# A change to a kernel

A Trainium2 kernel in raw Bass. Each change is traced through the code before it is run; then its result is given, and at the end why.

## The inputs

From the reference program:

~~~python
kernel_name = 'mk_seq_preln_d2_jaxref_r8_5d52ce'
~~~

The reference program's inputs, by name, type and shape:

~~~text
L0_attn_x: float32 [2, 512, 512]
L0_attn_wq: float32 [512, 512]
L0_attn_bq: float32 [512]
L0_attn_wk: float32 [512, 128]
L0_attn_bk: float32 [128]
L0_attn_wv: float32 [512, 128]
L0_attn_bv: float32 [128]
L0_ffn_w1: float32 [1376, 512]
L0_ffn_w2: float32 [1376, 512]
L0_ffn_w3: float32 [512, 1376]
L1_attn_W_in: float32 [2048, 512]
L1_attn_conv_w: float32 [1024, 4]
L1_attn_conv_b: float32 [1024]
L1_attn_Wx: float32 [64, 1024]
L1_attn_dt_ln_w: float32 [32]
L1_attn_b_ln_w: float32 [16]
L1_attn_c_ln_w: float32 [16]
L1_attn_Wdt: float32 [1024, 32]
L1_attn_dt_bias: float32 [1024]
L1_attn_A: float32 [1024, 16]
L1_attn_D_param: float32 [1024]
L1_attn_W_out: float32 [512, 1024]
L1_ffn_base_w: float32 [512, 512]
L1_ffn_base_b: float32 [512]
L1_ffn_A: float32 [64, 512]
L1_ffn_B: float32 [16, 512, 64]
L1_ffn_router_w: float32 [16, 512]
~~~

## The kernel

This version passes the check below. Parts that the changes do not touch are left out, as marked.

~~~python
import itertools
import math
from contextlib import ExitStack
import numpy as np
import concourse.bass as bass
from concourse import mybir
F32 = mybir.dt.float32
BF16 = mybir.dt.bfloat16
U32 = mybir.dt.uint32
ALU = mybir.AluOpType
ACT = mybir.ActivationFunctionType
AXX = mybir.AxisListType.X
P = 128
NB, S, E = 2, 512, 512
NT = NB * S // P
TS_ = S // P
# ... lines 17 to 24 left out
KROWS = PARTS * HD
HF = 1376
NH = -(-HF // P)
BLK = 64
EDGES_N = 15
W12, W3 = range(2)
PAIRS = [tuple(range(p, min(p + 2, NH))) for p in range(0, NH, 2)]
EARLY = [(W12, 0), (W3, 0), (W3, 1)]
LATE = [(W12, h) for h in range(1, NH)] + [(W3, k) for k in range(2, len(PAIRS))]
# ... lines 34 to 43 left out
TURN = [sum(v % 2 == u % 2 for v, _ in ORDER[:t]) for t, (u, i) in enumerate(ORDER)]
# ... lines 45 to 50 left out
def plan():
    step, turn, copies, gate_up, part = 1.55, 2.8, 3.5, 7.8, 0.97
    at_, pe = {}, 0.0
    after = lambda us: math.ceil(us / step)
# ... lines 55 to 72 left out
W3_BEFORE = {h: sum(len(PAIRS[k]) for m, k in LATE[:LATE.index((W12, h))] if m == W3) + 2 * min(h, 2) for h in range(1, NH)}
DI, NS, RK, KC = 1024, 16, 32, 4
DC = DI // P
SP_ = 80
NK = DC * NB
PER = NS // 2
NQ = NK * PER
BQ_ = DC * PER
POOL_P = (3, 7)
BY_POOL = [q for q in range(NQ) if q % PER in POOL_P]
RANK = [sum(p % PER not in POOL_P for p in range(q)) for q in range(NQ + 1)]
# ... lines 84 to 107 stand in the diff
WO_FROM, WO_STEP = (70, 145, 197, 236), (11, 11, 10, 5)
WO_AT = {}
for g, t in WO_TILES:
    for i, c in enumerate(WO_GROUPS[g][1]):
        WO_AT.setdefault(WO_FROM[g] + WO_STEP[g] * t + i, []).append((g, t, c))
ADD_AT = {}
for g, t in WO_TILES:
    ADD_AT.setdefault((WO_FROM[g] + WO_STEP[g] * t + len(WO_GROUPS[g][1]) + 1) // 2, []).append(TS_ * g + t)
NADD = len(WO_TILES) + TS_
NE, RR = 16, 64
LC = RR + NE
NF4 = np.array([-1.0, -0.6961928009986877, -0.5250730514526367, -0.39491748809814453, -0.28444138169288635,
# ... lines 120 to 140 left out
SIGNS = sign_args()
CONSTS = {}
def constants():
    at, parts = 0, []
    def put(name, a):
        nonlocal at
        full = np.zeros((P, a.shape[1]), np.float32)
        full[:a.shape[0]] = a
        CONSTS[name] = (at, a.shape[1])
        parts.append(full)
        at += a.shape[1]
    p = np.arange(P)
    put("ident", np.eye(P, dtype=np.float32))
    mean = np.zeros((SP_, SP_), np.float32)
# ... lines 155 to 164 stand in the diff
        t = f(ang).astype(np.float32)
        t = np.concatenate([t, t], 1).reshape(TS_, P, HD).transpose(1, 0, 2).reshape(P, TS_ * HD)
        put(name, t)
    put("iota", np.tile(np.arange(NE, dtype=np.float32), (P, 1)))
    put("edge_bias", np.tile(np.array([c for _, c in SIGNS], np.float32), (P, 1)))
    put("eps", np.full((P, 1), 1e-6, np.float32))
    put("one", np.ones((P, 1), np.float32))
    put("mhalf", np.full((P, 4), -0.5, np.float32))
    return np.concatenate(parts, 1)
CONST = constants()
def build(nc, x, cst, wqkv, bqkv, w1, w2, w3, w_in, conv, wx, lnw, wdt, acol, w_out, base_w, base_b, lora_a, lora_b, out):
    ctx = ExitStack()
    with ctx:
        sem = lambda name: ctx.enter_context(nc.semaphore(name))
        arena = ctx.enter_context(nc.sbuf_tensor("arena", [P, 53200], F32))
        psum = ctx.enter_context(nc.psum_tensor("psum", [P, 8 * BANK], F32))
        def at(off, n, rows=P):
            return arena[0:rows, off:off + n]
        def at16(off, n, rows=P):
            return arena[0:rows, off:off + n // 2].bitcast(BF16)
        def bank(b, n=1, rows=P):
            return psum[0:rows, b * BANK:(b + n) * BANK]
        X = at(0, NT * E).rearrange("p (i e) -> p i e", e=E)
        XNT = at(4096, EC * NB * S).rearrange("p (c t) -> p c t", c=EC)
        NCST = CONST.shape[1]
        C = at(8192, NCST)
        const = lambda name, rows=P: C[0:rows, CONSTS[name][0]:CONSTS[name][0] + CONSTS[name][1]]
        assert NCST <= 1408
        small = 9600
# ... lines 194 to 231 left out
        DQ = at(o, 2 * 2 * E).rearrange("p (k w e) -> p k w e", k=2, w=2); o += 4 * E
# ... lines 233 to 235 left out
        EACC = [at(39976, 2 * BANK), at(R0 + 11008, 2 * BANK)]
# ... lines 237 to 243 left out
        ETERM = at(o, 4 * BANK).rearrange("p (k n) -> p k n", k=2); o += 4 * BANK
        AM = at(o, RING * 4 * 16).rearrange("p (k q n) -> p k q n", k=RING, q=4); o += RING * 64
        assert o <= 53200, o
        U = at(R0, DC * NB * S).rearrange("p (b c t) -> p b c t", b=NB, c=DC)
        BR = at(R0 + 8192, NS * S).rearrange("p (n t) -> p n t", n=NS)
        CR = at(R0 + 16384, NS * S).rearrange("p (n t) -> p n t", n=NS)
        o = R0 + 24576
        DB = at(o, 4 * S).rearrange("p (k n t) -> p k n t", k=2, n=2); o += 4 * S
        CV = at(o, 2 * S).rearrange("p (k t) -> p k t", k=2)
        G = [at(o, 2 * S), at(o + 2 * S, 2 * S), at(39460, 2 * S)]; o += 4 * S
        assert o <= 39460
        GN = len(G)
# ... lines 256 to 266 stand in the diff
        HF_ = at(46504, HN * 2 * S).rearrange("p (k t) -> p k t", k=HN)
        DBP = at(49576, 2 * S).rearrange("p (n t) -> p n t", n=2)
        WU = at(46504, EC * DI).rearrange("p (c n) -> p c n", c=EC)
        WX = at(50600, DC * SP_).rearrange("p (c n) -> p c n", c=DC)
        GT = at(50600, S)
# ... lines 272 to 279 stand in the diff
        BF = at(R0, NE * RR * E // P).rearrange("p (c n) -> p c n", c=NE * RR // P)
        o = R0 + 8192
        BW = at(o, EC * E).rearrange("p (c n) -> p c n", c=EC); o += EC * E
        LA = at(o, EC * LC).rearrange("p (c n) -> p c n", c=EC); o += EC * LC
# ... lines 284 to 297 left out
        ld_x = [sem("ld_x0"), sem("ld_x1")]
        ld_const, ld_qkv, ld_w3, ld_scan, ld_wo, ld_moe = (
            sem(n) for n in ("ld_const", "ld_qkv", "ld_w3", "ld_scan", "ld_wo", "ld_moe"))
        ld_w12 = [sem("ld_w12_%d" % k) for k in range(4)]
        init_done = sem("init_done")
        ln_var, ln_rstd, ln_xn, ln_tr, ln_ev = (sem(n) for n in ("ln_var", "ln_rstd", "ln_xn", "ln_tr", "ln_ev"))
        qkv_done, rope_read, rope_done, v_done = (sem(n) for n in ("qkv_done", "rope_read", "rope_done", "v_done"))
        sk_ready, sk_tr, qt_ev = (sem(n) for n in ("sk_ready", "sk_tr", "qt_ev"))
        max_ps, max_read, ms_ready, mt_tr, mt_ev, ld_rows = (
            sem(n) for n in ("max_ps", "max_read", "ms_ready", "mt_tr", "mt_ev", "ld_rows"))
        st_ps, exp_done, pv_done, os_ev, et_tr, et_used, x_attn = (
            sem(n) for n in ("st_ps", "exp_done", "pv_done", "os_ev", "et_tr", "et_used", "x_attn"))
        am_done, w3_v, e_term, e_add, w3_dq, w3_tr, w3_ev, mark_done = (
            sem(n) for n in ("am_done", "w3_v", "e_term", "e_add", "w3_dq", "w3_tr", "w3_ev", "mark_done"))
        edge_done = [sem("edge_done_a"), sem("edge_done_b")]
        nf_v, dq_done, dq_tr, dq_ev, gu_ps, silu_done, ht_done, y_ps, x_ffn = (
            sem(n) for n in ("nf_v", "dq_done", "dq_tr", "dq_ev", "gu_ps", "silu_done", "ht_done", "y_ps", "x_ffn"))
# ... lines 315 to 323 stand in the diff
        dbp_done, da_done, dbu_done, scan_done, g_done, ysum, y_done = (
            sem(n) for n in ("dbp_done", "da_done", "dbu_done", "scan_done", "g_done", "ysum", "y_done"))
        abs_done = sem("abs_done")
        wo_ps, x_scan = sem("wo_ps"), sem("x_scan")
        lg_ps, lg_ev, lg_sub, lg_exp, route_done, z_done, z_tr, z_ev, out_ps, out_done, st_out = (
            sem(n) for n in ("lg_ps", "lg_ev", "lg_sub", "lg_exp", "route_done", "z_done", "z_tr", "z_ev", "out_ps",
                             "out_done", "st_out"))
        bias_done = sem("bias_done")
        dve_step, act_step, pool_step = sem("dve_step"), sem("act_step"), sem("pool_step")
        ROWS_LD = 2 * REP * 16
        class Steps:
            def __init__(self, eng, s):
                self.eng, self.s, self.n = eng, s, 0
            def step(self, ins):
                self.n += 1
                ins.then_inc(self.s, 1)
                return self.n
            def wait(self, n=None):
                self.eng.wait_ge(self.s, self.n if n is None else n)
        block = ctx.enter_context(nc.Block())
        V, A, G_, T = nc.vector, nc.scalar, nc.gpsimd, nc.tensor
# ... lines 345 to 365 left out
        def _(sp):
            xv = x.rearrange("(i p) e -> p i e", p=P)
            sp.dma_start(X[:, 0:TS_, :], xv[:, 0:TS_, :]).then_inc(ld_x[0], 16)
            sp.dma_start(C, cst).then_inc(ld_const, 16)
            sp.dma_start(WQ, wqkv.rearrange("(c p) n -> p c n", p=P)).then_inc(ld_qkv, 16)
            sp.dma_start(BQ, bqkv.broadcast_to([P, 768])).then_inc(ld_qkv, 16)
            sp.dma_start(X[:, TS_:NT, :], xv[:, TS_:NT, :]).then_inc(ld_x[1], 16)
            def load_w12(h):
                n = ht_rows(h)
                sp.dma_start(WR[0:n, h % RING, 0, :], w1[h * P:h * P + n, :]).then_inc(ld_w12[h % RING], 16)
                sp.dma_start(WR[0:n, h % RING, 1, :], w2[h * P:h * P + n, :]).then_inc(ld_w12[h % RING], 16)
# ... lines 377 to 381 left out
            for g in range(NG):
                sp.wait_ge(mt_ev, g + 1)
                for m in range(2):
                    for j in range(REP):
                        sp.dma_start(QT[KROWS + m:KROWS + m + 1, g % 4, j, :],
                                     MTS[REP * m + j:REP * m + j + 1, g % 2, :]).then_inc(ld_rows, 16)
            for h in range(RING, NH):
                sp.wait_ge(dq_done, 2 * (h - RING + 1))
                load_w12(h)
            sp.wait_ge(dq_done, 2 * NH)
            wi = w_in.rearrange("(c p) n -> p c n", p=P)
            sp.dma_start(WU, wi[:, :, 0:DI]).then_inc(ld_wu, 16)
            sp.dma_start(CP, conv.rearrange("(c p) n -> p c n", p=P)).then_inc(ld_scan, 16)
            sp.dma_start(WX, wx.rearrange("(c p) n -> p c n", p=P)).then_inc(ld_scan, 16)
            sp.dma_start(LW, lnw).then_inc(ld_scan, 16)
            sp.dma_start(WD, wdt).then_inc(ld_scan, 16)
# ... lines 398 to 410 stand in the diff
                    sp.dma_start(WO, wo[:, 4:8, :]).then_inc(ld_wo, 16)
                if k == 13:
                    sp.wait_ge(wo_ps, 2 * TS_)
                    sp.dma_start(WO, wo[:, 0:4, :]).then_inc(ld_wo, 16)
                    sp.dma_start(BF, lora_b.rearrange("(c p) n -> p c n", p=P)).then_inc(ld_moe, 16)
            sp.wait_ge(wo_ps, 3 * TS_)
            sp.dma_start(WO, wo[:, 4:8, :]).then_inc(ld_wo, 16)
            sp.wait_ge(dbu_done, RANK[NQ])
            sp.wait_ge(dbp_done, len(BY_POOL))
            sp.dma_start(BW, base_w.rearrange("(c p) n -> p c n", p=P)).then_inc(ld_moe, 16)
            sp.dma_start(LA, lora_a.rearrange("(c p) n -> p c n", p=P)).then_inc(ld_moe, 16)
            sp.dma_start(BB, base_b.broadcast_to([P, E])).then_inc(ld_moe, 16)
            ov = out.rearrange("(i p) e -> p i e", p=P)
            for i in range(NT):
                sp.wait_ge(out_done, i + 1)
                sp.dma_start(ov[:, i, :], X[:, i, :]).then_inc(st_out, 16)
            sp.wait_ge(st_out, 16 * NT)
        @block.vector
        def _(dve):
            own = Steps(dve, dve_step)
            def statistics(k, half):
# ... lines 432 to 434 left out
                else:
                    dve.wait_ge((None, x_attn, x_ffn, x_scan)[k],
# ... lines 437 to 441 left out
                for i in tiles:
                    own.wait(n - TS_ + 1 + i % TS_)
                    m = own.step(V.bn_aggr(MV[:, i, :], ST6[:, i, :]))
                own.wait(m)
                V.tensor_scalar(VARE[:, tiles[0]:tiles[0] + TS_], MV[:, tiles[0]:tiles[0] + TS_, 1], 1e-5, None,
                                ALU.add).then_inc(ln_var, 1)
            def normalise(k, tiles=range(NT)):
                for i in tiles:
                    if i % TS_ == 0:
                        dve.wait_ge(ln_rstd, 2 * k + i // TS_ + 1)
                    if NT * k + i >= 2:
                        dve.wait_ge(ln_tr, NT * k + i - 1)
                    V.tensor_scalar(XN[:, i % 2, :], X[:, i, :], MV[:, i, 0:1], RSTD[:, i:i + 1],
                                    ALU.subtract, ALU.mult).then_inc(ln_xn, 1)
# ... lines 456 to 465 left out
            def rope(i):
# ... lines 467 to 471 left out
                own.wait()
# ... lines 473 to 583 left out
            def edge(t):
                u, i = ORDER[t]
                unit, k, done = LATE[u], TURN[t], edge_done[u % 2]
# ... lines 587 to 598 left out
                else:
                    for w in range(2):
                        part = half_of(acc, w)
                        dve.wait_ge(done, 2 * k - 1 + w)
                        V.scalar_tensor_tensor(part, half_of(mark, w), step, part, ALU.mult, ALU.add).then_inc(done, 1)
            def scale_codes(h, acc):
                n, am = ht_rows(h), AM[0:ht_rows(h), h % RING]
                for w in range(2):
                    if h >= 2:
                        dve.wait_ge(dq_tr, 2 * (h - 2) + w + 1)
                    dst = DQ[0:n, h % 2, w].rearrange("p (b k) -> p b k", k=BLK)
                    src = acc[:, w].rearrange("p (b k) -> p b k", k=BLK)
# ... lines 611 to 619 left out
            def w3_finish(k, acc):
                per, at_ = P // (BLK // 2), 0
                for p in PAIRS[k]:
                    n = ht_rows(p)
                    nb = n // (BLK // 2)
                    src = acc[:, :, at_:at_ + n].rearrange("p g (b k) -> p g b k", k=BLK // 2)
                    dst = W3G[:, :, p * P:p * P + n].rearrange("p g (b k) -> p g b k", k=BLK // 2)
# ... lines 627 to 680 left out
            def convolve(j):
                b, c = divmod(j, DC)
                dve.wait_ge(u_ps, j + 1)
                if j >= 2:
                    dve.wait_ge(u_done, j - 1)
                ps, cv = bank(j % 2), CV[:, j % 2, :]
                own.step(V.tensor_scalar(cv, ps, CP[:, c, KC - 1:KC], CP[:, c, KC:KC + 1], ALU.mult, ALU.add))
                for lag in range(1, KC):
                    own.wait()
# ... lines 690 to 692 left out
                        own.step(ins)
                    else:
                        ins.then_inc(conv_done, 1)
            def scaled_rows(b):
# ... lines 697 to 712 stand in the diff
                V.tensor_tensor(D[k % 2], D[k % 2], bank(DT), ALU.add).then_inc(d_done, 1)
            def clear(b):
                V.memset(psum[:, b * BANK:b * BANK + 1], 0.0).then_inc(zero_done, 1)
            def times_b(q):
                if q % PER in POOL_P:
# ... lines 718 to 724 stand in the diff
                    dve.wait_ge(scan_done, RANK.index(r - 1))
                V.tensor_tensor(DB[:, r % 2], bank(0).unsqueeze(1).broadcast_to([P, 2, S]), BR[:, 2 * p:2 * p + 2, :], ALU.mult)\
                 .then_inc(dbu_done, 1)
            def scan(q):
                if q % PER in POOL_P:
                    dve.wait_ge(dbp_done, BY_POOL.index(q) + 1)
                    db = DBP
                else:
                    dve.wait_ge(dbu_done, RANK[q] + 1)
                    db = DB[:, RANK[q] % 2]
                dve.wait_ge(da_done, 2 * q + 2)
                if q >= HN:
                    dve.wait_ge(g_done, q - HN + 1)
                V.tensor_tensor_scan(HF_[:, q % HN, :], bank(2 + 2 * (q % 2), 2), db.rearrange("p n t -> p (n t)"), 0.0,
                                     ALU.mult, ALU.add).then_inc(scan_done, 1)
            def gate(k):
                b, c = divmod(k, DC)
                dve.wait_ge(ysum, PER * (k + 1))
                dve.wait_ge(gs_done, k + 1)
                V.tensor_tensor(U[:, b, c, :], bank(YS), GT, ALU.mult).then_inc(y_done, 1)
            def add_scan(a, i, ps):
                dve.wait_ge(wo_ps, a + 1)
# ... lines 747 to 769 stand in the diff
                    times_b(q + 1)
                scan(q)
                for a in ADD_AT.get(q, ()):
                    g, t = divmod(a, TS_)
                    add_scan(a, TS_ * WO_GROUPS[g][0] + t, bank(MISC))
                if k >= 1 and p == 1:
                    gate(k - 1)
                if k + 1 < NK and p == 3:
# ... lines 778 to 785 stand in the diff
            for t in range(TS_):
                add_scan(len(WO_TILES) + t, TS_ + t, bank(2 + t))
            statistics(3, 1)
            normalise(3, range(TS_, NT))
            dve.wait_ge(ld_moe, 64)
            dve.wait_ge(ln_xn, 4 * NT)
            V.tensor_tensor(X, X, BB.unsqueeze(1).broadcast_to([P, NT, E]), ALU.add).then_inc(bias_done, 1)
            dve.wait_ge(bias_done, 1)
            r8 = lambda q: R8[:, q, :]
            rb = lambda a, n: a.unsqueeze(2).broadcast_to([P, NT, n])
            dve.wait_ge(lg_ev, NT)
            own.step(V.tensor_reduce(r8(0), LG[:, :, RR:LC], AXX, ALU.max))
            own.wait()
            V.tensor_tensor(PB, LG[:, :, RR:LC], rb(r8(0), NE), ALU.subtract).then_inc(lg_sub, 1)
            dve.wait_ge(lg_exp, 1)
            own.step(V.reduce_sum(r8(1), PB, AXX))
            own.wait()
            own.step(V.reciprocal(r8(2), r8(1)))
            own.wait()
            own.step(V.tensor_tensor(OH1, PB, rb(r8(2), NE), ALU.mult))
            own.wait()
            for i in range(NT):
                own.step(V.max(V8[:, i, :], OH1[:, i, :]))
            for i in range(NT):
                own.wait()
                own.step(V.max_index(I8[:, i, :], V8[:, i, :], OH1[:, i, :]))
            own.wait()
            own.step(V.tensor_copy(IF, I8[:, :, 0:2]))
            own.step(V.tensor_tensor(r8(3), V8[:, :, 0], V8[:, :, 1], ALU.add))
            own.wait()
            own.step(V.tensor_scalar(r8(0), r8(3), 1e-6, None, ALU.add))
            own.wait()
            own.step(V.reciprocal(r8(1), r8(0)))
            own.wait()
            own.step(V.tensor_scalar(r8(2), r8(1), 0.5, None, ALU.mult))
            own.wait()
            own.step(V.tensor_tensor(ROUTE_W, V8[:, :, 0:2], rb(r8(2), 2), ALU.mult))
            iota = const("iota").unsqueeze(1).broadcast_to([P, NT, NE])
            for k, oh in enumerate((OH1, OH2)):
                own.wait()
                own.step(V.tensor_tensor(oh, iota, rb(IF[:, :, k], NE), ALU.is_equal))
                own.wait()
                own.step(V.tensor_tensor(oh, oh, rb(ROUTE_W[:, :, k], NE), ALU.mult))
            own.wait()
            own.step(V.tensor_tensor(PB, OH1, OH2, ALU.add))
            own.wait()
            def low_rank(i):
                if i >= 2:
                    dve.wait_ge(z_tr, i - 1)
                V.tensor_tensor(Z[:, i % 2], PB[:, i, :].unsqueeze(2).broadcast_to([P, NE, RR]),
                                LG[:, i, 0:RR].unsqueeze(1).broadcast_to([P, NE, RR]), ALU.mult).then_inc(z_done, 1)
# ... lines 837 to 844 left out
        def _(pool):
# ... lines 846 to 853 left out
            def sums(lo, hi):
                for s in range(lo, hi):
                    u, i = divmod(s, EDGES_N)
                    if i:
# ... lines 858 to 862 left out
                        dst = codes(EARLY[u]) if i == EDGES_N - 1 else acc
                        G_.tensor_tensor(dst, acc, like(ETERM[:, s % 2], EARLY[u]), ALU.add).then_inc(e_add, 1)
            def stack(g, part):
# ... lines 866 to 869 left out
                if part == 0:
# ... lines 871 to 876 left out
                    own.wait()
                    own.step(G_.tensor_tensor(RES, r, sk[:, :, :, 0, :], ALU.subtract))
                elif part == 1:
                    own.wait()
                    own.step(G_.tensor_copy(sk[:, :, :, 4, :], RES))
                    own.wait()
# ... lines 883 to 886 left out
                else:
                    for dst, src in ((1, 4), (3, 0), (5, 0)):
                        own.step(G_.tensor_copy(k[:, :, dst, :], k[:, :, src, :]))
                    own.wait()
                    own.step(G_.tensor_copy(q[:, :, :, 5, :], LO[:, :, 0:REP]))
                    own.wait()
                    G_.tensor_copy(k[:, :, 2, :], LO[:, :, REP]).then_inc(sk_ready, 1)
            def split_max(g):
# ... lines 895 to 898 left out
                own.wait()
# ... lines 900 to 914 left out
            def times_u(k):
                b, c = divmod(k, DC)
                pool.wait_ge(d_done, k + 1)
                pool.wait_ge(u_done, NK if k else 1)
                if k >= 2:
                    pool.wait_ge(dup_done, k - 1)
                G_.tensor_tensor(DU[:, k % 2, :], D[k % 2], U[:, b, c, :], ALU.mult).then_inc(du_done, 1)
# ... lines 922 to 928 stand in the diff
                else:
                    pool.wait_ge(u_ps, NK)
                G_.tensor_tensor(DBP, DU[:, k % 2, :].unsqueeze(1).broadcast_to([P, 2, S]), BR[:, 2 * p:2 * p + 2, :], ALU.mult)\
                  .then_inc(dbp_done, 1)
# ... lines 933 to 942 stand in the diff
            pool_times_b(AHEAD[-1])
            for q in range(NQ):
                k, p = q // PER, q % PER
                times_c(q)
                if p == 3 and k + 1 < NK:
# ... lines 948 to 952 left out
        def _(act):
            own = Steps(act, act_step)
            def evac_ln(k, tiles=range(NT)):
                for i in tiles:
                    act.wait_ge(ln_tr, NT * k + i + 1)
# ... lines 958 to 977 left out
            def sign(s):
# ... lines 979 to 986 left out
                src = codes(unit)
                made[s] = own.step(A.activation(like(EMARK[:, s % 2], unit), src, ACT.Sign, scale=float(SIGNS[i][0]),
                                                bias=const("edge_bias", src.shape[0])[:, i:i + 1]))
            def signs(lo, hi):
                for s in range(lo, hi):
# ... lines 992 to 996 left out
                    own.wait(made[s])
                    if i == 0:
                        dst = EACC[u % 2]
                        if u >= 2:
                            act.wait_ge(e_add, (EDGES_N - 1) * (u - 1))
                    else:
                        dst = ETERM[:, s % 2]
# ... lines 1004 to 1007 left out
            def mark(t):
# ... lines 1009 to 1014 left out
                src = codes(unit)
                A.activation(like(MARK[:, t % NMARK], unit), src, ACT.Sign, scale=float(SIGNS[i][0]),
                             bias=const("edge_bias", src.shape[0])[:, i:i + 1]).then_inc(mark_done, 1)
            for n in range(-3, NG + 1):
                for t in range(TS_):
# ... lines 1020 to 1030 left out
                    if t == 0:
                        if n >= 1:
# ... lines 1033 to 1035 left out
                            A.activation(OS[:, (n - 1) % 2, :], bank(6), ACT.Copy).then_inc(os_ev, 1)
# ... lines 1037 to 1048 left out
            def silu(h, b):
# ... lines 1050 to 1053 left out
                A.activation(SG[0:n, b * S:b * S + S], bank(2 + b)[0:n], ACT.Silu).then_inc(silu_done, 1)
            def evac_w3(p):
                m = ht_rows(p)
                act.wait_ge(w3_tr, p + 1)
                A.activation(DQ3[0:m, p, :].rearrange("p (j q r) -> p j r q", j=2, r=2),
                             bank(p % 2)[0:m].rearrange("p (j r q) -> p j r q", j=2, r=2), ACT.Copy).then_inc(w3_ev, 1)
            for t in range(2, max(AT.values()) + 1):
# ... lines 1061 to 1068 left out
                for h in range(NH):
                    if t == AT.get(("copy_early", h)):
                        for p in W3_EARLY_AFTER[h]:
                            evac_w3(p)
                    for b in range(NB):
# ... lines 1074 to 1076 left out
            def silu_u(j):
                b, c = divmod(j, DC)
                act.wait_ge(conv_done, j + 1)
                A.activation(U[:, b, c, :], CV[:, j % 2, :], ACT.Silu).then_inc(u_done, 1)
            def squares(b):
# ... lines 1082 to 1089 stand in the diff
                act.wait_ge(ms_ps, b + 1)
# ... lines 1091 to 1124 stand in the diff
                    act.wait_ge(y_done, k)
                else:
                    act.wait_ge(ssm_ps, NB)
                A.activation(GT, bank(DT), ACT.Silu).then_inc(gs_done, 1)
                A.preload_act_table_set("natural_log_exp_and_others")
            def diagonal(k):
                if k:
                    act.wait_ge(ysum, PER * (k - 1) + 1)
                A.activation(DIAG, ident, ACT.Copy, scale=CP[:, k % DC, 6:7]).then_inc(diag_done, 1)
            def softplus(k, part):
                bias = CP[:, k % DC, 5:6]
                if part == 0:
# ... lines 1137 to 1139 left out
                    A.activation(D[k % 2], bank(DT), ACT.Relu, bias=bias).then_inc(mx_done, 1)
                    act.wait_ge(mx_done, k + 1)
                    A.activation(bank(DT), bank(DT), ACT.Abs, bias=bias).then_inc(abs_done, 1)
# ... lines 1143 to 1145 left out
                else:
                    own.wait()
                    A.activation(bank(DT), bank(DT), ACT.Ln, bias=const("one")).then_inc(sp_done, 1)
            def decay(q, h):
                k, n = q // PER, 2 * (q % PER) + h
# ... lines 1151 to 1154 left out
                    act.wait_ge(scan_done, q - 1)
                A.activation(psum[:, at_ + h:at_ + S], D[k % 2][:, h:S], ACT.Exp,
                             scale=AC[:, NS * (k % DC) + n:NS * (k % DC) + n + 1]).then_inc(da_done, 1)
            for j in range(NK):
                if j == DC:
# ... lines 1160 to 1170 stand in the diff
                        softplus(0, part)
                    diagonal(0)
                    act.wait_ge(zero_done, 1)
# ... lines 1174 to 1195 stand in the diff
                    A.preload_act_table_set("natural_log_exp_and_others")
                if k and p == 0:
                    silu_gate(k - 1)
                if k + 1 < NK and p == 2:
                    softplus(k + 1, 0)
                if k + 1 < NK and p == 3:
                    softplus(k + 1, 1)
                    softplus(k + 1, 2)
                if p == 5 and k + 1 < NK:
                    diagonal(k + 1)
            silu_gate(NK - 1)
            evac_ln(3)
            for i in range(NT):
                act.wait_ge(lg_ps, i + 1)
                A.activation(LG[:, i, :], bank(4 + i % 2)[:, 0:LC], ACT.Copy).then_inc(lg_ev, 1)
            act.wait_ge(lg_sub, 1)
            A.activation(PB, PB, ACT.Exp).then_inc(lg_exp, 1)
# ... lines 1213 to 1219 left out
        def _(pe):
            def transpose_ln(k, tiles=range(NT)):
                for i in tiles:
# ... lines 1223 to 1227 left out
                    mm.then_inc(ln_tr, 1)
# ... lines 1229 to 1248 left out
            def turn_stack(g, r):
# ... lines 1250 to 1252 left out
                dst = bank(7)[0:KROWS].bitcast(BF16)
# ... lines 1254 to 1338 left out
            def out_part(rng, i):
                k, (lo, hi) = NT * rng + i, Y_RANGES[rng]
                pe.wait_ge(ht_done, 2 * hi)
                pe.wait_ge(w3_ev, hi)
# ... lines 1343 to 1381 left out
            def to_u(j, part):
                b, c = divmod(j, DC)
                if j >= 2 and part == 0:
                    pe.wait_ge(conv_done, j - 1)
                for e in range(2 * part, 2 * part + 2):
                    mm = T.matmul(bank(j % 2), WU[:, e, c * P:c * P + P], XNT[:, e, b * S:b * S + S],
                                  start=(e == 0), stop=(e == EC - 1))
                if part:
                    mm.then_inc(u_ps, 1)
            def to_ssm(j):
                b, c = divmod(j, DC)
                pe.wait_ge(u_done, j + 1)
                mm = T.matmul(bank((5, YS)[b])[0:SP_], WX[:, c, :], U[:, b, c, :], start=(c == 0), stop=(c == DC - 1))
                if c == DC - 1:
                    mm.then_inc(ssm_ps, 1)
            def mean_square(b):
# ... lines 1398 to 1419 stand in the diff
                    pe.wait_ge(pn_done, b + 1)
                if k == 1:
                    pe.wait_ge(d_done, 1)
                if k >= 2:
                    pe.wait_ge(gs_done, k - 1)
                T.matmul(bank(DT), WD[:, c * P:c * P + P], PN[b][0:RK], start=True, stop=True).then_inc(dt_ps, 1)
            def copy_du(k):
                pe.wait_ge(du_done, k + 1)
                if k:
                    pe.wait_ge(dbu_done, RANK[PER * k])
# ... lines 1430 to 1448 stand in the diff
            def sum_states(q, h):
                k, p = q // PER, q % PER
                if h == 0:
                    pe.wait_ge(g_done, q + 1)
                    if q == 0:
                        pe.wait_ge(ss_ev, NB)
                    elif p == 0:
                        pe.wait_ge(y_done, k)
                    if p == 0:
                        pe.wait_ge(diag_done, k + 1)
                        T.matmul(bank(YS), DIAG, U[:, k // DC, k % DC, :], start=True, stop=False)
                mm = T.matmul(bank(YS), ident, G[q % GN][:, h * S:h * S + S], start=False, stop=(p == PER - 1 and h == 1))
                if h:
                    mm.then_inc(ysum, 1)
            def to_gate(k, e):
# ... lines 1464 to 1470 left out
                mm = T.matmul(bank(DT), WG[:, k % 2, e, :], XNT[:, e, b * S:b * S + S], start=(e == 0), stop=(e == EC - 1))
                if e == EC - 1:
                    mm.then_inc(g_ps, 1)
            def out_scan(b, t, c, ps, first, last):
                mm = T.matmul(ps, U[:, b, c, t * P:t * P + P], WO[:, c % 4, :], start=first, stop=last)
                if last:
                    mm.then_inc(wo_ps, 1)
            def out_group(g, t, c):
                b, cs = WO_GROUPS[g]
                if c == cs[0]:
                    if t == 0:
                        pe.wait_ge(ld_wo, 16 * (g + 1))
# ... lines 1483 to 1490 stand in the diff
            for q in range(NQ + LAG):
                k, p = q // PER, q % PER
                for h in range(2):
                    u = 2 * q + h
                    if p == PER - 2 and h == 0 and k + 1 < NK:
                        copy_du(k + 1)
                    if q >= LAG:
                        sum_states(q - LAG, h)
                    if q < NQ and p == 1 and h == 0 and k + 1 < NK:
                        delta_in(k + 1)
# ... lines 1501 to 1510 stand in the diff
            pe.wait_ge(wo_ps, len(WO_TILES))
            pe.wait_ge(y_done, NK)
            pe.wait_ge(gs_done, NK)
            transpose_ln(3, range(2))
            for i, c in itertools.product(range(TS_), WO_REST):
                if i == 0 and c == WO_REST[0]:
                    pe.wait_ge(y_done, NK - 1)
                if i == 0 and c == WO_REST[-1]:
                    pe.wait_ge(y_done, NK)
                out_scan(1, i, c, bank(2 + i), c == WO_REST[0], c == WO_REST[-1])
            transpose_ln(3, range(2, NT))
            pe.wait_ge(x_scan, NADD)
# ... lines 1523 to 1589 left out
~~~

## The check

Each version is built for the chip and then run in the instruction-level simulator with its race detector on. The run must end, and the outputs must be finite and agree with the reference within bounds. A version can fail by a data race, a semaphore race, a deadlock, NaN or inf, wrong values, a read of memory that it has not written, or a refusal by the build. The simulator fills memory that was never written with NaN and refuses most reads of bytes that still belong to an earlier tile.

## Change 1, to the kernel above

~~~diff
--- before.py
+++ after.py
@@ -84,24 +84,6 @@
 AHEAD = {q - (2 if q % BQ_ == PER - 1 else 4): q for q in BY_POOL}
 LAG = 2
 GATE_U = (9, 10, 11, 13)
-FRONT = NS + 2
-ROW_J = {j: range(4 * (j - DC - 4), 4 * (j - DC - 4) + 4) for j in range(DC + 4, NK)}
-ROWS = []
-def rows():
-    r = [[("B", b, n) for n in range(NS)] for b in range(NB)]
-    c = [[("C", b, n) for n in range(NS)] for b in range(NB)]
-    ROWS.extend(r[0] + c[0])
-    for n in range(0, NS, 2):
-        ROWS.extend(r[1][n:n + 2] + c[1][n:n + 2])
-rows()
-ROW = {row: i for i, row in enumerate(ROWS)}
-ROW_AT = {}
-for i, row in enumerate(ROWS):
-    if row[1] == 0 and i >= FRONT:
-        ROW_AT.setdefault(i - FRONT, []).append(i)
-    elif row[1] == 1:
-        j, f = divmod(i - 2 * NS, 4)
-        ROW_AT.setdefault(2 * (BQ_ - PER) + 3 + int(3.1 * j + 0.8 * f), []).append(i)
 WO_GROUPS = [(0, (0, 1, 2, 3)), (0, (4, 5, 6, 7)), (1, (0, 1, 2, 3)), (1, (4, 5))]
 WO_REST = (6, 7)
 WO_TILES = [(g, t) for g in range(len(WO_GROUPS)) for t in range(TS_)]
@@ -155,10 +137,6 @@
     for a, n in ((0, RK), (RK, NS), (64, NS)):
         mean[a:a + n, a:a + n] = 1.0 / n
     put("mean", mean)
-    pick = np.zeros((SP_, NS), np.float32)
-    for part in range(3):
-        pick[32 * part:32 * part + NS] = np.eye(NS)
-    put("pick", pick)
     freq = (1.0 / 10000.0 ** (np.arange(0, HD, 2, dtype=np.float32) / np.float32(HD))).astype(np.float32)
     ang = np.arange(S, dtype=np.float32)[:, None] * freq[None, :]
     for name, f in (("cos", np.cos), ("sin", np.sin)):
@@ -256,11 +234,10 @@
         D = [at(40484, S), at(52321, S)]
         WG = at(41000, 2 * EC * P).rearrange("p (k c n) -> p k c n", k=2, c=EC)
         WO = at(42024, 4 * E).rearrange("p (c n) -> p c n", c=4)
-        SS, SQ, RMS, RES2 = (at(42024 + S * k, S, SP_) for k in range(4))
-        WB = at16(42024 + S, 2 * S, SP_).rearrange("p (k t) -> p k t", k=2)
+        SS, SQ, RMS = (at(42024 + S * k, S, SP_) for k in range(3))
+        ROWS = nc.dram_tensor("rows", (NB, 2, NS, S), F32, kind="Internal").ap()
         DU = at(44072, 2 * S).rearrange("p (k t) -> p k t", k=2)
         PN = [at(45096, S, SP_), at(45096 + S, S, SP_)]
-        BS = at16(46120, S, SP_)
         AC = at(46376, P)
         HN = 3
         HS = at(46504, HN * 2 * S).rearrange("p (k n t) -> p k n t", k=HN, n=2)
@@ -272,8 +249,6 @@
         CP = at(51240, DC * 7).rearrange("p (c n) -> p c n", n=7)
         LW = at(51296, 1, SP_)
         WD = at(51297, DI, RK)
-        CS = at16(52833, S, SP_)
-        PICK = at16(small + 144, NS * P, SP_).rearrange("p (n m) -> p n m", n=NS)
         MISC, YS, DT = 1, 6, 7
         DIAG = C[:, CONSTS["cos"][0]:CONSTS["cos"][0] + P]
         assert CONSTS["sin"] == (CONSTS["cos"][0] + P // 2, P // 2)
@@ -315,9 +290,8 @@
         u_ps, conv_done, u_done, g_ps, gs_done, ssm_ps, ss_ev, sq_done, ms_ps, rr_done, pn_done = (
             sem(n) for n in ("u_ps", "conv_done", "u_done", "g_ps", "gs_done", "ssm_ps", "ss_ev", "sq_done",
                              "ms_ps", "rr_done", "pn_done"))
-        pick_done, cs_done, bs_done, row_ps, row_ev, zero_done = (
-            sem(n) for n in ("pick_done", "cs_done", "bs_done", "row_ps", "row_ev", "zero_done"))
-        hi_done, res_done, mid_done, diag_done = (sem(n) for n in ("hi_done", "res_done", "mid_done", "diag_done"))
+        zero_done, diag_done, st_rows = (sem(n) for n in ("zero_done", "diag_done", "st_rows"))
+        ld_b, ld_c = ([sem("ld_%s%d" % (x, p)) for p in range(PER)] for x in "bc")
         dt_ps, sp_done, mx_done, d_done, du_done, dup_done = (
             sem(n) for n in ("dt_ps", "sp_done", "mx_done", "d_done", "du_done", "dup_done"))
         ld_wu, ld_ac, ld_wg = sem("ld_wu"), sem("ld_ac"), [sem("ld_wg0"), sem("ld_wg1")]
@@ -398,13 +372,43 @@
             sp.wait_ge(w3_tr, NH)
             sp.dma_start(AC, acol).then_inc(ld_ac, 16)
             wo = w_out.rearrange("(c p) n -> p c n", p=P)
+            def spread(buf, p, b, x, done):
+                rows = ROWS[b, x, 2 * p:2 * p + 2, :].rearrange("n t -> (n t)").unsqueeze(0)
+                sp.dma_start(buf[:, 2 * p:2 * p + 2, :].rearrange("p n t -> p (n t)"), rows.broadcast_to([P, 2 * S])).then_inc(done[p], 16)
+            def put_rows(b):
+                sp.wait_ge(pn_done, b + 1)
+                for x, a in enumerate((RK, 64)):
+                    sp.dma_start(ROWS[b, x], PN[b][a:a + NS]).then_inc(st_rows, 16)
+                sp.wait_ge(st_rows, 32 * (b + 1))
+            def next_rows(p):
+                q = BQ_ - PER + p
+                if q in BY_POOL:
+                    sp.wait_ge(dbp_done, BY_POOL.index(q) + 1)
+                else:
+                    sp.wait_ge(dbu_done, RANK[q] + 1)
+                spread(BR, p, 1, 0, ld_b)
+                sp.wait_ge(g_done, q + 1)
+                spread(CR, p, 1, 1, ld_c)
             for k in range(NK):
+                if k == 2:
+                    put_rows(0)
+                    for p in range(PER):
+                        spread(BR, p, 0, 0, ld_b)
+                        if p:
+                            spread(CR, p - 1, 0, 1, ld_c)
+                    spread(CR, PER - 1, 0, 1, ld_c)
+                if k == DC + 1:
+                    for p in range(PER - 2):
+                        next_rows(p)
                 if k >= 2:
                     sp.wait_ge(g_ps, k - 1)
                 c = k % DC
                 sp.dma_start(WG[:, k % 2], wi[:, :, DI + c * P:DI + c * P + P]).then_inc(ld_wg[k % 2], 16)
+                if k == DC + 1:
+                    for p in range(PER - 2, PER):
+                        next_rows(p)
                 if k == 4:
-                    sp.wait_ge(cs_done, NB)
+                    put_rows(1)
                     sp.dma_start(WO, wo[:, 0:4, :]).then_inc(ld_wo, 16)
                 if k == 10:
                     sp.wait_ge(wo_ps, TS_)
@@ -697,16 +701,6 @@
                 dve.wait_ge(rr_done, b + 1)
                 dve.wait_ge(ss_ev, b + 1)
                 V.scalar_tensor_tensor(PN[b], SS, LW[:, 0:1], RMS, ALU.mult, ALU.mult).then_inc(pn_done, 1)
-            def split(b, part):
-                x, last = divmod(part, 2)
-                dst, a = ((BS, RK), (CS, 64))[x]
-                src, hi, mid, res = (t[a:a + NS] for t in (PN[b], WB[:, 0], WB[:, 1], RES2))
-                if last:
-                    dve.wait_ge(mid_done, NB * b + x + 1)
-                    V.tensor_tensor(dst[64:64 + NS], res, mid, ALU.subtract).then_inc((bs_done, cs_done)[x], 1)
-                else:
-                    dve.wait_ge(hi_done, NB * b + x + 1)
-                    V.tensor_tensor(res, src, hi, ALU.subtract).then_inc(res_done, 1)
             def delta(k):
                 dve.wait_ge(mx_done, k + 1)
                 dve.wait_ge(sp_done, k + 1)
@@ -718,7 +712,7 @@
                     return
                 k, p, r = q // PER, q % PER, RANK[q]
                 if k % DC == 0:
-                    dve.wait_ge(row_ev, ROW["B", k // DC, 2 * p + 1] + 1)
+                    dve.wait_ge(ld_b[p], 16 * (k // DC + 1))
                 if p == 0:
                     dve.wait_ge(dup_done, k + 1)
                 if r >= 2:
@@ -747,23 +741,15 @@
                 if a >= TS_:
                     dve.wait_ge(x_scan, a - TS_ + 1)
                 V.tensor_tensor(X[:, i, :], X[:, i, :], ps, ALU.add).then_inc(x_scan, 1)
-            dve.wait_ge(ln_tr, 3 * NT)
-            own.step(V.memset(CS, 0.0))
-            own.step(V.memset(BS, 0.0))
-            own.wait()
-            V.tensor_copy(PICK, const("pick", SP_).unsqueeze(2).broadcast_to([SP_, NS, P])).then_inc(pick_done, 1)
             clear(3)
             for j in range(NK):
                 convolve(j)
                 if j == DC + 1:
                     scaled_rows(0)
-                for part in {DC + 2: (0,), DC + 3: (1, 2), DC + 4: (3,)}.get(j, ()):
-                    split(0, part)
+                    clear(5)
                 if j == NK - 2:
                     delta(0)
             times_b(0)
-            dve.wait_ge(row_ev, FRONT)
-            clear(5)
             for q in range(NQ):
                 k, p = q // PER, q % PER
                 if q + 1 < NQ:
@@ -778,8 +764,6 @@
                     delta(k + 1)
                 if q == 12:
                     scaled_rows(1)
-                if 13 <= q < 21 and q % 2:
-                    split(1, (q - 13) // 2)
             statistics(3, 0)
             gate(NK - 1)
             normalise(3, range(TS_))
@@ -922,7 +906,7 @@
             def pool_times_b(q):
                 k, p, i = q // PER, q % PER, BY_POOL.index(q)
                 if k % DC == 0:
-                    pool.wait_ge(row_ev, ROW["B", k // DC, 2 * p + 1] + 1)
+                    pool.wait_ge(ld_b[p], 16 * (k // DC + 1))
                 pool.wait_ge(du_done, k + 1)
                 if i:
                     pool.wait_ge(scan_done, BY_POOL[i - 1] + 1)
@@ -933,10 +917,12 @@
             def times_c(q):
                 k, p = q // PER, q % PER
                 if k % DC == 0:
-                    pool.wait_ge(row_ev, ROW["C", k // DC, 2 * p + 1] + 1)
+                    pool.wait_ge(ld_c[p], 16 * (k // DC + 1))
                 pool.wait_ge(scan_done, q + 1)
                 if q >= GN:
                     pool.wait_ge(ysum, q - GN + 1)
+                if q == 0:
+                    pool.wait_ge(u_done, NK)
                 G_.tensor_tensor(G[q % GN], HF_[:, q % HN, :], CR[:, 2 * p:2 * p + 2, :].rearrange("p n t -> p (n t)"), ALU.mult)\
                   .then_inc(g_done, 1)
             times_u(0)
@@ -1082,8 +1068,6 @@
                 act.wait_ge(ssm_ps, b + 1)
                 if b:
                     act.wait_ge(pn_done, b)
-                    act.wait_ge(cs_done, b)
-                    act.wait_ge(bs_done, b)
                 A.activation(SQ, bank((5, YS)[b])[0:SP_], ACT.Square).then_inc(sq_done, 1)
                 A.activation(SS, bank((5, YS)[b])[0:SP_], ACT.Copy).then_inc(ss_ev, 1)
             def root(b):
@@ -1091,34 +1075,6 @@
                 own.step(A.activation(RMS, bank((DT, MISC)[b])[0:SP_], ACT.Ln, bias=const("eps", SP_)))
                 own.wait()
                 A.activation(RMS, RMS, ACT.Exp, scale=-0.5).then_inc(rr_done, 1)
-            def split(b, part):
-                x, last = divmod(part, 2)
-                dst, a = ((BS, RK), (CS, 64))[x]
-                src, hi, mid, res = (t[a:a + NS] for t in (PN[b], WB[:, 0], WB[:, 1], RES2))
-                if last:
-                    act.wait_ge(res_done, NB * b + x + 1)
-                    A.activation(dst[32:32 + NS], res, ACT.Copy)
-                    A.activation(mid, res, ACT.Copy).then_inc(mid_done, 1)
-                else:
-                    if x == 0:
-                        act.wait_ge(pn_done, b + 1)
-                        act.wait_ge(pick_done, 1)
-                    if b:
-                        act.wait_ge(row_ps, 2 * NS)
-                    A.activation(dst[0:NS], src, ACT.Copy)
-                    A.activation(hi, src, ACT.Copy).then_inc(hi_done, 1)
-            def row(i):
-                kind, b, n = ROWS[i]
-                q = BQ_ - PER + n // 2
-                act.wait_ge(row_ps, i + 1)
-                if b and kind == "C":
-                    act.wait_ge(g_done, q + 1)
-                elif b and q in BY_POOL:
-                    act.wait_ge(dbp_done, BY_POOL.index(q) + 1)
-                elif b:
-                    act.wait_ge(dbu_done, RANK[q] + 1)
-                A.activation((BR if kind == "B" else CR)[:, n, :], bank(4 + i % 2 if i < FRONT else MISC), ACT.Copy)\
-                 .then_inc(row_ev, 1)
             def silu_gate(k):
                 act.wait_ge(g_ps, k + 1)
                 if k:
@@ -1160,11 +1116,7 @@
                     squares(0)
                 if j == DC + 1:
                     root(0)
-                for i in ROW_J.get(j, ()):
-                    row(i)
                 silu_u(j)
-                for part in {DC + 1: (0,), DC + 2: (1, 2), DC + 3: (3,)}.get(j, ()):
-                    split(0, part)
                 if j == NK - 3:
                     A.preload_act_table_set("natural_log_exp_and_others")
                     for part in range(3):
@@ -1174,22 +1126,14 @@
                     act.wait_ge(ld_ac, 16)
                     for h in range(2):
                         decay(0, h)
-            for i in range(ROW_J[NK - 1][-1] + 1, FRONT):
-                row(i)
             A.preload_act_table_set("natural_log_exp_and_others")
-            act.wait_ge(row_ev, FRONT)
             act.wait_ge(zero_done, 2)
             for q in range(1, NQ):
                 k, p = q // PER, q % PER
                 for h in range(2):
                     decay(q, h)
-                for u in (2 * q - 4, 2 * q - 3):
-                    for i in ROW_AT.get(u, ()):
-                        row(i)
                 if q == 1:
                     squares(1)
-                if 12 <= q < 20 and q % 2 == 0:
-                    split(1, (q - 12) // 2)
                 if q == 11:
                     A.preload_act_table_set("natural_log")
                     root(1)
@@ -1398,22 +1342,6 @@
                 pe.wait_ge(sq_done, b + 1)
                 pe.wait_ge(ss_ev, b + 1)
                 T.matmul(bank((DT, MISC)[b])[0:SP_], const("mean", SP_), SQ, start=True, stop=True).then_inc(ms_ps, 1)
-            def row(i):
-                kind, b, n = ROWS[i]
-                if i == 0:
-                    pe.wait_ge(pick_done, 1)
-                if n == 0:
-                    pe.wait_ge(cs_done if kind == "C" else bs_done, b + 1)
-                if 2 <= i < FRONT:
-                    pe.wait_ge(row_ev, i - 1)
-                elif i == FRONT:
-                    pe.wait_ge(conv_done, NK)
-                elif i == 2 * NS:
-                    pe.wait_ge(x_scan, TS_)
-                elif i > FRONT:
-                    pe.wait_ge(row_ev, i)
-                T.matmul(bank(4 + i % 2 if i < FRONT else MISC), PICK[:, n, :], CS if kind == "C" else BS,
-                         start=True, stop=True).then_inc(row_ps, 1)
             def delta_in(k):
                 b, c = divmod(k, DC)
                 if k == 0 or k == DC:
@@ -1430,19 +1358,13 @@
                 T.matmul(bank(0), ident, DU[:, k % 2, :], start=True, stop=True).then_inc(dup_done, 1)
             for j in range(NK):
                 to_u(j, 0)
-                for i in ROW_J.get(j, ())[0:2]:
-                    row(i)
                 to_u(j, 1)
                 if j:
                     to_ssm(j - 1)
                 if j == DC:
                     mean_square(0)
-                for i in ROW_J.get(j, ())[2:]:
-                    row(i)
                 if j == DC + 3:
                     delta_in(0)
-            for i in range(ROW_J[NK - 1][-1] + 1, FRONT):
-                row(i)
             pe.wait_ge(conv_done, NK - 1)
             copy_du(0)
             to_ssm(NK - 1)
@@ -1483,8 +1405,6 @@
                         pe.wait_ge(y_done, DC * b + cs[-1] + 1)
                     if g == 0 and t == 0:
                         pe.wait_ge(rr_done, NB)
-                    elif g == 1 and t == 0:
-                        pe.wait_ge(row_ev, len(ROWS))
                     else:
                         pe.wait_ge(x_scan, TS_ * g + t)
                 out_scan(b, t, c, bank(MISC), c == cs[0], c == cs[-1])
@@ -1501,10 +1421,8 @@
                     if q < NQ and u % NS in GATE_U:
                         to_gate(k, GATE_U.index(u % NS))
                     if u == 20:
-                        pe.wait_ge(row_ev, 2 * NS)
+                        pe.wait_ge(conv_done, NK)
                         mean_square(1)
-                    for i in ROW_AT.get(u, ()):
-                        row(i)
                     for g, t, c in WO_AT.get(u, ()):
                         out_group(g, t, c)
             pe.wait_ge(scan_done, NQ)
~~~

### Trace

1. The hunks, in order.
 - Module level: `FRONT`, `ROW_J`, the list `ROWS`, `ROW`, `ROW_AT` and the constant `pick` go.
 - Buffers: `RES2`, `WB`, `BS`, `CS`, `PICK` go. `ROWS` becomes a DRAM tensor of (2, 2, 16, 512) F32.
 - Semaphores: eight go; `st_rows`, eight `ld_b` and eight `ld_c` arrive.
 - SP: `spread`, `put_rows`, `next_rows`, called at k = 2, 4 and 9.
 - DVE: `split`, the memsets, the `ln_tr` wait and the PICK copy go. `clear(5)` moves to j = 9. `times_b` waits on `ld_b`.
 - Pool: waits move to `ld_b` and `ld_c`, and `times_c(0)` gains a `u_done` wait.
 - ACT and PE: `row` and `split` go; `mean_square(1)` waits on `conv_done`; the g = 1, t = 0 case loses its `row_ev` wait.

2. Operands of the store and spread. `ROWS[b, x]` is [16, 512]. The source `PN[b][a:a + NS]` with a = 16 or 64 is 16 partitions of 512, and B = 16:32, C = 64:80 match the removed `split`. The spread reads [2, 512], flattened to [1, 1024] and broadcast to [128, 1024]; its destination rows 2p and 2p+1 of `BR` are contiguous within each partition. F32 to F32 needs no cast, so SP may issue it. `broadcast_to` on DRAM is also used for `bqkv`. Shapes agree.

3. Does a spread read DRAM before the store lands? `put_rows` issues two stores of +16 each and waits `st_rows` for 32, then 64. The Trainium skill states in its DMA page that only the full increment shows the data landed, and that one queue does not order two DMAs. Here 32 is the full count of both stores, and the second pair starts only after it. b = 1 writes other DRAM bytes. Closed by `sp.wait_ge(st_rows, 32 * (b + 1))`.

4. Can two increments meet one wait on `ld_b[p]`? Each semaphore gets 16 for b = 0 and 16 for b = 1. For p = 0, `times_b(0)` waits 16. The second spread is issued only after `dbu_done` reaches `RANK[56]+1`, long after that wait. For p = 3, only Pool waits, and the second spread follows `dbp_done` of q = 59. `ld_c[p]` is waited by Pool alone, and its second spread follows `g_done` 57+p. One DMA in flight per semaphore; no race.

5. Overwriting `BR` and `CR` for b = 1. The last b = 0 reader of rows 2p, 2p+1 is q = 56+p. `next_rows(p)` waits for that q's `dbu_done` or `dbp_done` before B, and `g_done` q+1 before C. p = 0: q = 56, g_done 57; p = 7: q = 63, in `BY_POOL`, then g_done 64. At q = 64, `times_b` waits `ld_b[0]` at 32 and `times_c` waits `ld_c[0]` at 32. Both directions hold.

6. First fill of `BR`, R0+8192 to R0+16384, and `CR` up to R0+24576. Do FFN accesses there remain? SP waits `pn_done` 1, which follows `rr_done` from ACT, `ms_ps` from PE after eight `to_ssm`, and DVE's own queue. Those engines' earlier work precedes it. Pool's edge sums are consumed through `e_add` before the codes are used. `U` ends at R0+8192, so convolution outputs do not overlap.

7. Deadlock on SP. k = 0 and 1 load both `WG` slots without these waits. At k = 2 SP waits for `pn_done` 1, produced at DVE j = 9; that chain needs no later SP load. At k = 4, after `g_ps` 3 (near q = 22), `pn_done` 2 came from q = 12. At k = 9, entered after `g_ps` 7, p = 0..5 need g_done 57..62, which need b = 0 rows and `WG` of k ≤ 7, already loaded. `WG` for k = 8 is loaded too. Then `g_ps` 8 comes from u = 125, and p = 6, 7 need g_done 63, 64. Pool's b(67) issues around q = 63 and needs `ld_b[3]`, behind g_done 59 and dbp of 59; b(71) around q = 69 needs g_done 63 and dbp of 63. `WG` k = 9 is first used near q = 76. No cycle.

8. Does the `WO` load at k = 4 overwrite live data? `WO` covers 42024 to 44072, over `SS`, `SQ`, `RMS`. `pn_done` 2 follows the last read of `SS` and `RMS`, and `SQ` is read before `ms_ps` 2. `PN` begins at 45096. Clear.

9. Waits that left with the rows. `G[0]` and `CV` share one address, because `o` is not advanced after `CV`. Formerly `row_ev` put ACT past the last `silu_u`. Now `times_c(0)` carries `pool.wait_ge(u_done, NK)`, so all CV reads are finished. `DBP` overlaps `WU`, and its first writer keeps `u_ps` NK. `HF_` also overlaps `WU`, but DVE waited `u_ps` 16 in `convolve(15)`. `squares(1)` rewrites `SS` and `SQ` after `pn_done` 1, whose chain includes the matmul reading `SQ`.

10. PSUM. `clear(5)` sits inside `if j == DC + 1`, once. Bank 5's ssm result was read by ACT before `ss_ev` 1 and `rr_done`, which `scaled_rows(0)` waited on. No rows write banks 4 or 5 any more, so column 0 of bank 5 stays zero until `decay(1)`, behind `zero_done` 2. Decay h = 1 starts at column 1, leaving that zero. Bank 1: `mean_square(1)` waits `conv_done` 16, the last reader of bank 1. Output group 0 waits `rr_done` 2. For g = 1, t = 0 the `else` gives `x_scan` ≥ 4.

11. `clear(3)` lost `ln_tr` 3*NT. Could an LN transpose still use bank 3? The transpose banks are in left-out lines. The waits before `transpose_ln(3, range(2))` are on `y_done` and `gs_done`, the readers of banks 6 and 7, which points away from bank 3. The gate product used bank 3; ACT's `silu` read it, and DVE's `hidden` waited for `silu_done`. `decay(0)` waits `zero_done` 1. Nothing printed collides.

12. Leftovers. `pick` goes, so constant offsets shift by 16, but `const` and `DIAG` look them up. Net semaphores rise by nine, against the 256 on the core in the skill's overview, of which some are reserved. Values now keep full F32 rather than three BF16 parts.

13. Forecast: the riskiest new access is Pool's first write to `G[0]` over `CV`, closed by `pool.wait_ge(u_done, NK)`; next is the b = 1 spread, closed by the waits in `next_rows`. No fault appears in the printed lines; the residual doubt is bank 3 and the builder's handling of the internal DRAM tensor. A pass is expected.

Verdict before the run: it passes the check (chance of passing: 85 in 100).

### Result

The version passed the check. It also gave the right result on a Trainium2 chip.

## Why change 1 passed

A near version failed with a data race:

~~~text
RaceCondition: Single-core race (core 0)
WRITE(arena) without proper synchronization with prior op READ(arena) which is Activation instruction #574, but this WRITE is only synchronized with Activation instructions through #573.
Prior Instruction I-5937 : ACT Activation wait:S[conv_done]>=16 out=[dt.float32@arena_set+18448:[[53200, 128], [1, 512]]] in=[dt.float32@arena_set+37904:[[53200, 128], [1, 512]], 0, 1, 0] func=ActivationFunctionType.Silu  update:S[u_done]++1
[cut]
~~~

From that version to this one:

~~~diff
--- before.py
+++ after.py
@@ -922,4 +922,6 @@
                 if q >= GN:
                     pool.wait_ge(ysum, q - GN + 1)
+                if q == 0:
+                    pool.wait_ge(u_done, NK)
                 G_.tensor_tensor(G[q % GN], HF_[:, q % HN, :], CR[:, 2 * p:2 * p + 2, :].rearrange("p n t -> p (n t)"), ALU.mult)\
                   .then_inc(g_done, 1)
~~~

The weakest point is Pool's first product with `CR`. `CV` and `G[0]` start at the same offset: `CV = at(o, 2 * S)` does not advance `o`, and `G = [at(o, 2 * S), ...]` follows. So `times_c(0)`, which writes `G[0]`, overwrites both convolution buffers that ACT's `silu_u` reads.

The old kernel held Pool back through `row_ev`: `times_c(0)` waited for row `("C", 0, 1)`, index 17, so for 18 row copies. ACT issues the last of these after its j loop, hence after every `silu_u`. The change replaces that wait with `pool.wait_ge(ld_c[p], 16 * (k // DC + 1))`, a DMA count that says nothing about ACT's last `silu_u`.

`if q == 0: pool.wait_ge(u_done, NK)` restores the order, because each `silu_u` increments `u_done` when it completes and NK is 16.

The near version lacks only these two lines. Its message names a prior ACT Silu that waits `conv_done` >= 16, so j = 15, reads at 37904 and increments `u_done`; the unnamed write is synchronized only through Activation #573, one short of #574. The addresses identify the write: the output at 18448 is `U[:, 1, 7, :]`, which is R0+7680, so R0 is 10768, `CV` and `G[0]` start at 37392, and the read at 37904 is `CV[:, 1, :]`, inside the `G[0]` that `times_c(0)` writes. The rule is in the code (shared address) and in the message (unordered write after read); the Trainium skill likewise says engines synchronize only through semaphores.

The trace in hindsight. The forecast was right. Step 9 decided it: it found the shared address of `CV` and `G[0]` and the line that orders them.

Step 2 is false in "a = 16 or 64" and "B = 16:32": `RK` is 32, so a is 32 or 64 and B is 32:48; the shapes agree all the same. Step 10's "the last reader of bank 1" holds for the readers before `mean_square(1)`; `add_scan` reads `bank(MISC)`, which is bank 1, later. Step 11 is false in its list of the waits before `transpose_ln(3, range(2))`: PE also waits there for `scan_done` NQ and for `wo_ps`, and `scan` reads banks 2 to 5, so those waits do not point away from bank 3.

The other recounted figures hold: the `st_rows` counts 32 and 64, `g_done` 57 to 64, and nine more semaphores net (`zero_done` and `diag_done` are kept; `st_rows`, `ld_b` and `ld_c` make 17 new against eight removed).

Step 6 leaned on partly left-out edge code, and step 11 on left-out transpose banks. The pass settles both doubts for the simulator, and that the build accepts the internal DRAM tensor.

To carry over. When a change replaces a compute-engine semaphore by a DMA semaphore, list every buffer sharing an address that the old wait also protected, and check that each old reader still has a completion wait before the new first write.
